# A change to a kernel

A Trainium2 kernel in raw Bass. Each change is traced through the code before it is run; then its result is given, and at the end why.

## The inputs

From the reference program:

~~~python
kernel_name = 'mk_conv_seq_d2_conv_nhwc384_r4_8acd6d'
~~~

The reference program's inputs, by name, type and shape:

~~~text
x: float32 [16, 16, 16, 96]
L0_conv_n1_g: float32 [96]
L0_conv_n1_b: float32 [96]
L0_conv_w_in: float32 [96, 192]
L0_conv_b_in: float32 [192]
L0_conv_k_conv: float32 [3, 3, 1, 192]
L0_conv_on_g: float32 [192]
L0_conv_on_b: float32 [192]
L0_conv_w_out: float32 [192, 96]
L0_conv_b_out: float32 [96]
L0_conv_n2_g: float32 [96]
L0_conv_n2_b: float32 [96]
L0_conv_w1: float32 [96, 384]
L0_conv_b1: float32 [384]
L0_conv_w2: float32 [384, 96]
L0_conv_b2: float32 [96]
L1_conv_norm1_scale: float32 [96]
L1_conv_norm1_bias: float32 [96]
L1_conv_Wu: float32 [96, 96]
L1_conv_bu: float32 [96]
L1_conv_Wg: float32 [96, 96]
L1_conv_bg: float32 [96]
L1_conv_A: float32 [96, 96]
L1_conv_norm2_scale: float32 [96]
L1_conv_norm2_bias: float32 [96]
L1_conv_mlp_w1: float32 [96, 384]
L1_conv_mlp_b1: float32 [384]
L1_conv_mlp_w2: float32 [384, 96]
L1_conv_mlp_b2: float32 [96]
~~~

## The kernel

This version passes the check below. Parts that the changes do not touch are left out, as marked.

~~~python
from contextlib import ExitStack
import concourse.bass as bass
from concourse import mybir
F32 = mybir.dt.float32
F32R = mybir.dt.float32r
ALU = mybir.AluOpType
ACT = mybir.ActivationFunctionType
IMAGES, SIDE, D = 16, 16, 96
INNER, HIDDEN, STEPS = 2 * D, 4 * D, 8
DECAY, GAIN = 0.6, 0.4
P = 128
TOKENS = SIDE * SIDE
TILES = IMAGES // 2
TILE = 2 * TOKENS
CHUNKS = TILE // P
HB = INNER - P
HJ = HIDDEN // P
ROW = SIDE + 2
IMG = (SIDE + 1) * ROW
BANK = 512
AT_A = BANK - IMG
# ... lines 22 to 32 stand in the diff
WO_COPIES = 5
L1_COPIES = 8
# ... lines 35 to 42 left out
def tile_known(t):
    return not isinstance(t, int) or 0 <= t < TILES
def peeled(i, k):
    return isinstance(i, int) and i == k
def is_last(t):
    return peeled(t, TILES - 1)
def wait(engine, sem, count):
    if not isinstance(count, int) or count > 0:
        engine.wait_ge(sem, count)
def build(nc, x, cols_d, rows_d, w0_d, w1_d, mix_d, ident_d, out):
    x_d = x.rearrange("(t i p) f -> t p i f", i=2, p=P)
    out_d = out.rearrange("(t i p) f -> t p i f", i=2, p=P)
    with ExitStack() as ctx:
        def sb(name, cols, dt=F32, rows=P):
            return ctx.enter_context(nc.sbuf_tensor(name, [rows, cols], dt))
# ... lines 58 to 61 left out
        bank = {b: ctx.enter_context(nc.psum_tensor(f"bank{b}", [P, 512], F32)) for b in (0, 1, 4, 5)}
        bank[2], bank[3] = pA[:, 0:BANK], pA[:, BANK:2 * BANK]
        bank[6], bank[7] = pM[:, 0:BANK], pM[:, BANK:2 * BANK]
        pB = bank[1]
        cols = sb("cols", len(COLS))
        rows = sb("rows", 3 * D)
# ... lines 68 to 70 left out
        ident = sb("ident", P)
# ... lines 72 to 77 left out
        wi_h, w1_h, m1_h, ug_h = (sb(n, c, F32R) for n, c in (
            ("wi_h", 384), ("w1_h", 384), ("m1_h", 384), ("ug_h", 2 * D)))
        wi_l, w1_l, m1_l, ug_l = (sb(n, c, F32R) for n, c in (
# ... lines 81 to 91 left out
            return cols[0:n, k:k + 1]
        x_all = sb("x_all", TILES * CHUNKS * D)
# ... lines 94 to 100 stand in the diff
        xc1, xc2 = (sb(f"xc{k}", TILE) for k in (1, 2))
        xh1, xh2, xh3, xh4 = (sb(f"xh{k}", TILE, F32R) for k in (1, 2, 3, 4))
        xl1, xl2, xl3, xl4 = (sb(f"xl{k}", TILE, F32R) for k in (1, 2, 3, 4))
# ... lines 104 to 107 left out
        mcA, mcB = sb("mcA", TILE), sb("mcB", TOKENS)
        xb, x2 = sb("xb", CHUNKS * D), sb("x2", CHUNKS * D)
        xr = sb("xr", CHUNKS * D)
        hid = sb("hid", HJ * TILE)
# ... lines 112 to 118 stand in the diff
            "w1_loaded", "ones_set", "pads_zero", "x_rows_set", "p_zero", "lhs_ready", "lhs_psum", "wi_ready",
            "onb_ready", "wo_psum", "wo_copied", "wo_ready", "brow_ready", "w1_high", "w1_low",
            "x_ones", "trx_first", "p_first_psum", "tap0_first", "conv_first",
            "lhs1_ready", "diag_act", "diag_dve", "diag_pool", "first_b_psum", "first_b_ready", "l1_psum", "l1_copied", "prep_high", "prep_low",
            "x_even_loaded", "x_odd_loaded", "bn1_step", "var1_ready", "ln1_step", "xn1_ready", "trx_done", "x1_split", "x1_lo",
            "p_psum", "tap0_done", "conv_step", "cT_done", "local_ready", "mix_done", "mixed_ready",
# ... lines 125 to 132 stand in the diff
        def x_tile(t):
            return x_all[:, bass.ts(t, CHUNKS * D)]
# ... lines 135 to 155 left out
        def ln2_bank(t):
            return bank[1 if is_last(t) else 6]
        def ln3_bank(t):
            return bank[1 if peeled(t, 0) else T_BANK]
# ... lines 160 to 174 stand in the diff
            return rec((0, 0, 1, 0, 1, 0, 1)[k], h)
# ... lines 176 to 199 left out
        def _(sp):
# ... lines 201 to 205 left out
            sp.dma_start(w0[0:D, 0:3 * P], w0_d[0:D, 0:3 * P]).then_inc(s["w_in_loaded"], 16)
            load_x(1)
            sp.wait_ge(*x_landed(1))
            sp.dma_start(w0[:, 3 * P:W0_EARLY], w0_d[:, 3 * P:W0_EARLY]).then_inc(s["w0_loaded"], 16)
            sp.dma_start(w0[:, W0_EARLY:], w0_d[:, W0_EARLY:]).then_inc(s["w0_rest_loaded"], 16)
            sp.dma_start(mix[:, :].rearrange("p (k n) -> p k n", k=2),
                         mix_d.rearrange("(k p) n -> p k n", p=P)).then_inc(s["mix_loaded"], 16)
            sp.dma_start(rows[:, :], rows_d.broadcast_to([P, 3 * D])).then_inc(s["rows_loaded"], 16)
            load_x(2)
# ... lines 215 to 223 stand in the diff
            sp.wait_ge(s["y_stored"], 16 * (TILES + 1))
        @block.gpsimd
        def _(pool):
# ... lines 227 to 241 left out
            def inverse_std(rs, var, step):
                pool.tensor_tensor(rs[:, :], var[:, :], power[:, :], ALU.pow).then_inc(step, 1)
# ... lines 244 to 249 left out
            def add_row(res, v, row, ready):
                pool.tensor_tensor(res.rearrange("p (k c) -> p k c", c=D),
                                   v.rearrange("p (k c) -> p k c", c=D),
                                   row.unsqueeze(1).broadcast_to([P, CHUNKS, D]), ALU.add).then_inc(ready, 1)
# ... lines 254 to 337 left out
                        pool.tensor_tensor(x_tile(e), xr[:, :], x_tile(e), ALU.add).then_inc(s["x3_ready"], 1)
# ... lines 339 to 346 left out
                    setup_w_out()
# ... lines 348 to 358 stand in the diff
            def head(i):
                if i == TILES - 2:
                    ln3_std(0)
                if i == TILES - 1:
                    ln3_std(1)
            def turn():
                add_q(0, 1)
# ... lines 366 to 384 stand in the diff
            act.dma_start(cols[:, :], cols_d).then_inc(s["cols_loaded"], 16)
            act.dma_start(ident[:, :], ident_d).then_inc(s["ident_loaded"], 16)
            def split_high(xc, xh, src, done):
                act.activation(xc, src, ACT.Copy).then_inc(done, 1)
                act.activation(xh, src, ACT.Copy).then_inc(done, 1)
# ... lines 390 to 442 left out
            def setup_m1_high():
                act.activation(m1_h[0:D, :], m1_f[0:D, :], ACT.Copy).then_inc(s["prep_high"], 1)
            def gelu0(g, banks, parts=range(HJ)):
                if 0 in parts:
                    wait(act, s["w2_done"], g)
                for j in parts:
                    act.wait_ge(s["hid_psum"], 3 * g + j + 1)
                    act.activation(hid[:, j * TILE:(j + 1) * TILE], bank[banks[j]][:, :], ACT.Gelu,
# ... lines 451 to 460 stand in the diff
                act.wait_ge(s["ln1_step"], n + 1)
                act.wait_ge(*x_landed(n))
                wait(act, s["trx_done"], n)
                xt = x_tile(n)
                for k in range(2 if peeled(n, 0) else CHUNKS):
                    act.activation(xn1[:, k * D:(k + 1) * D], xt[:, k * D:(k + 1) * D], ACT.Copy,
                                   scale=rs1[:, k:k + 1]).then_inc(s["xn1_ready"], 1)
# ... lines 468 to 577 left out
            def evac_gu(c):
                if tile_known(c):
                    g_bank, u_bank = gu_bank(c)
                    act.wait_ge(s["gu_psum"], 2 * c + 1)
                    wait(act, s["q_ready"], QS * (c - 1))
                    act.activation(th[c % 2][0:D, :], bank[g_bank][0:D, :], ACT.Tanh, bias=B["g_half"][0:D],
                                   scale=0.5).then_inc(s["gu_ready"], 1)
                    act.wait_ge(s["gu_psum"], 2 * c + 2)
                    act.activation(nu[c % 2][0:D, :], bank[u_bank][0:D, :], ACT.Identity,
                                   bias=B["u_neg_half"][0:D], scale=-0.5).then_inc(s["gu_ready"], 1)
            def scale_rows(xn, v, rs, ready, which=range(CHUNKS)):
                for k in which:
                    act.activation(xn[:, k * D:(k + 1) * D], v[:, k * D:(k + 1) * D], ACT.Copy,
                                   scale=rs[:, k:k + 1]).then_inc(ready, 1)
            def normalize3(f):
# ... lines 593 to 609 stand in the diff
                    if peeled(c, 1):
                        gelu0(TILES - 1, M1_BANK, (j,))
                        if j == HJ - 1:
                            act.preload_act_table(ACT.Gelu_apprx_tanh)
                    if tile_known(g):
                        if j == 0:
                            wait(act, s["m2_done"], g)
# ... lines 617 to 641 stand in the diff
                           ones[D:D + 1, :].unsqueeze(1).broadcast_to([1, CHUNKS, P]), ACT.Copy)\
# ... lines 643 to 645 left out
        def _(dve):
            def pairs(v):
                return [v[:, 2 * a * D:2 * (a + 1) * D].rearrange("p (j c) -> p c j", j=2) for a in range(2)]
            def stats(st, var, sources, width, eps, step, ready, t, between=lambda a: None):
                for a, v in enumerate(sources):
                    dve.bn_stats(st[:, 6 * a:6 * a + 6], v).then_inc(step, 1)
                between(0)
                dve.wait_ge(step, 2 * t + 2)
                between(1)
                dve.tensor_scalar(var[:, :], st[:, 2:12:3], 1.0 / width, eps, ALU.mult, ALU.add).then_inc(ready, 1)
# ... lines 656 to 679 left out
            def first_tap(h, k, ready, count, done):
                acc, src = first_views(k, h)
                dve.wait_ge(s[ready], count)
                dve.scalar_tensor_tensor(out=acc, in0=src, scalar=col(f"kA{k}"), in1=acc,
                                         op0=ALU.mult, op1=ALU.add).then_inc(s[done], 1)
            def residual3(e, psum):
                dve.wait_ge(s["x2b_ready"], e + 1)
# ... lines 687 to 696 stand in the diff
                    wait(dve, s["gu_psum"], 2 * f)
                    dve.tensor_tensor(xl3[0:D, :], ln3_bank(f)[0:D, :], xh3[0:D, :].bitcast(F32), ALU.subtract)\
# ... lines 699 to 705 stand in the diff
                wait(dve, s["hid1_psum"], 3 * m)
                for h in range(2):
# ... lines 708 to 719 stand in the diff
                if i == TILES - 1:
                    ln3_stats(1)
            def body0(i):
# ... lines 723 to 790 left out
                if tile_known(m):
# ... lines 792 to 796 left out
                    for k in range(CHUNKS):
                        at = 2 * (k % 2) + k // 2
# ... lines 799 to 804 left out
            def step(c, k, halves=(0, 1)):
                if tile_known(c):
                    if k in (0, 2) and 0 in halves:
                        wait(dve, s["hs_step"], 2 * c - 1 + k // 2)
                    for h in halves:
                        dve.wait_ge(s["step_done"], HALF_STEPS * c + 2 * k + h + 1)
                        dve.scalar_tensor_tensor(out=moved(c, k + 1)[0:D, half(h)], in0=th[c % 2][0:D, half(h)],
                                                 scalar=1.0, in1=step_bank(k, h), op0=ALU.add, op1=ALU.mult)\
                           .then_inc(s["q_ready"], 1)
            def first_h(c):
# ... lines 815 to 821 stand in the diff
                for h in range(2):
                    dve.wait_ge(s["q_ready"], QS * c + QS - 1 + h)
                    dve.tensor_tensor(h8[0:D, half(h)], hs[c % 2][0:D, half(h)], q[c % 2][0:D, half(h)], ALU.add)\
                       .then_inc(s["h8_ready"], 1)
            def turn():
                for k in range(4):
# ... lines 828 to 841 stand in the diff
                    wait(dve, s["ln4_step"], m)
                    for h in range(2):
                        dve.wait_ge(s["trh_done"], m + 1 + h)
                        dve.tensor_tensor(x4[:, chunks(h)], last_bank(h)[:, 0:2 * D], x_tile(m)[:, chunks(h)], ALU.add)\
                           .then_inc(s["x4_ready"], 1)
                        dve.wait_ge(s["x4_ready"], m + 1 + h)
                        dve.bn_stats(st4[:, 6 * h:6 * h + 6], pairs(x4)[h]).then_inc(s["bn4_step"], 1)
# ... lines 849 to 891 stand in the diff
            run(dve, body0, body1, turn, head)
        @block.tensor
        def _(pe):
            def wc0(name, lo=0, hi=None, n=P):
                a, b = W0[name]
                return w0[0:n, a + lo:b if hi is None else a + hi]
            def wc1(name, lo=0, hi=None, n=P):
                a, b = W1[name]
                return w1[0:n, a + lo:b if hi is None else a + hi]
            def setup_w_in():
# ... lines 902 to 904 left out
                pe.matmul(bank[5][0:D + 1, 0:P], lhs_bA[:, :], ident[:, :], start=False, stop=True,
                          skip_group_check=True)
                pe.matmul(bank[5][0:D + 1, P:P + HB], lhs_bB[0:HB, :], ident[0:HB, 0:HB], start=False, stop=True,
                          skip_group_check=True)
# ... lines 909 to 950 left out
            def setup2():
                pe.matmul(bank[7][0:D, 0:384], lhs_m1[0:D, :], wc1("m1", n=D), start=True, stop=True)\
                  .then_inc(s["l1_psum"], 1)
            def transposes(dst, src, done, parts=range(CHUNKS)):
                for k in parts:
# ... lines 956 to 966 stand in the diff
                return pe.matmul(dst, wl, xh, start=False, stop=last)
            def mlp1(g, j, psum):
                if j == 0:
                    pe.wait_ge(s["x2_split"], 2 * g + 2)
                    wait(pe, s["gelu_done"], 3 * g)
# ... lines 972 to 978 left out
            def mlp2(e, j, psum, parts=range(CHUNKS)):
                if 0 in parts:
                    pe.wait_ge(s["gelu_done"], 3 * e + max(j + 1, 2))
                for k in parts:
                    last = pe.matmul(psum[:, k * D:(k + 1) * D],
                                     hid[:, j * TILE + k * P:j * TILE + (k + 1) * P],
                                     wc0("w2", j * D, (j + 1) * D), start=(j == 0 and k == 0),
                                     stop=(j == HJ - 1), skip_group_check=True)
                if j == HJ - 1 and CHUNKS - 1 in parts:
                    last.then_inc(s["w2_done"], 1)
            def ln3_transposes(f, parts=range(CHUNKS)):
                if 0 in parts:
                    pe.wait_ge(s["xn3_ready"], 4 * f + 4)
                    if peeled(f, 0):
                        pe.wait_ge(s["conv_step"], conv_count(TILES - 1, 8, 1))
                    elif peeled(f, 1):
                        pe.wait_ge(s["gelu_done"], 3 * (TILES - 2) + 1)
                    else:
                        wait(pe, s["x4_ready"], f - 1)
                transposes(ln3_bank(f), xn3, s["tr3_done"], parts)
            def gu(f, k):
# ... lines 1000 to 1008 left out
            def ln2_transposes(g, parts=range(CHUNKS)):
                if 0 in parts:
# ... lines 1011 to 1014 left out
                    elif not is_last(g):
                        pe.wait_ge(s["gelu_done"], 3 * g)
                transposes(ln2_bank(g), xn2, s["tr2_done"], parts)
            def rec_step(c, k, halves=(0, 1)):
                if tile_known(c):
# ... lines 1020 to 1026 stand in the diff
            passes = ((wi_h, xh1), (wi_l, xh1), (wi_h, xl1))
            def w_in_wait(f, n):
# ... lines 1029 to 1205 left out
            def turn():
                last = TILES - 1
                rec_step(0, 0)
                mlp2(last - 1, 0, bank[7])
                rec_step(0, 1)
                mlp2(last - 1, 1, bank[7])
                rec_step(0, 2)
                ln3_transposes(1)
# ... lines 1214 to 1330 stand in the diff
    "s3": "L1_conv_norm1_scale", "c3": "L1_conv_norm1_bias", "bu": "L1_conv_bu", "bg": "L1_conv_bg",
    "s4": "L1_conv_norm2_scale", "c4": "L1_conv_norm2_bias"}
def kernel(**inputs):
# ... lines 1334 to 1354 left out
    rows = np.concatenate([a["L0_conv_b_out"], a["L0_conv_b2"], a["L1_conv_mlp_b2"]])[None, :]
# ... lines 1356 to 1369 left out
    at = np.arange(SIDE)
# ... lines 1371 to 1382 left out
~~~

## The check

Each version is built for the chip and then run in the instruction-level simulator with its race detector on. The run must end, and the outputs must be finite and agree with the reference within bounds. A version can fail by a data race, a semaphore race, a deadlock, NaN or inf, wrong values, a read of memory that it has not written, or a refusal by the build. The simulator fills memory that was never written with NaN and refuses most reads of bytes that still belong to an earlier tile.

## Change 1, to the kernel above

~~~diff
--- before.py
+++ after.py
@@ -22,11 +22,13 @@
 AT_B = ROW + 2
 TAPS = [(dy, dx) for dy in (-1, 0, 1) for dx in (-1, 0, 1)]
 EPS0, EPS1 = 1e-5, 1e-6
-QS = 2 * STEPS - 1
+QS = 2 * (STEPS - 1)
 HALF_STEPS = 2 * (STEPS - 1)
 T_BANK = 0
 V_BANK = 6
-M1_BANK = (V_BANK, 7, 1)
+M1_BANK = (7, 1, 0)
+M1_NEXT = (7, 1, 4)
+VIA_DRAM = 3
 M1_LAST = (2, 3, 1)
 REC_BANK = (4, 2, 5, 3)
 P_BANKS = 5
@@ -94,7 +96,7 @@
         st1, var1, rs1 = sb("st1", 12), sb("var1", 4), sb("rs1", 4)
         st2, var2, rs2, ng2 = sb("st2", 12), sb("var2", 4), sb("rs2", 4), sb("ng2", 4)
         stm, varm, rsm = sb("stm", 12), sb("varm", 4), sb("rsm", 4)
-        st3, var3, rs3 = sb("st3", 12), sb("var3", 4), sb("rs3", 4)
+        st3, var3, rs3 = sb("st3", 12 * TILES), sb("var3", 4 * TILES), sb("rs3", 4 * TILES)
         st4, var4, rs4 = sb("st4", 12), sb("var4", 4), sb("rs4", 4)
         power, minus = (sb(n, 4) for n in ("power", "minus"))
         xn1, xn2, xn3, xn4 = (sb(f"xn{k}", CHUNKS * D) for k in (1, 2, 3, 4))
@@ -112,7 +114,11 @@
         th, nu, hs, q = ([sb(f"{n}{k}", TILE) for k in range(2)] for n in ("th", "nu", "hs", "q"))
         q_one, q_three = sb("q_one", TILE), sb("q_three", TILE)
         h8 = sb("h8", TILE)
-        x4, x4b, y = sb("x4", CHUNKS * D), sb("x4b", CHUNKS * D), sb("y", CHUNKS * D)
+        x4, y = sb("x4", CHUNKS * D), sb("y", CHUNKS * D)
+        x4b = [sb(f"x4b{k}", CHUNKS * D) for k in range(2)]
+        blocks3, blocks4 = sb("blocks3", CHUNKS * D), sb("blocks4", CHUNKS * D)
+        xt3, xt4 = sb("xt3", TILE), sb("xt4", TILE)
+        moved3, moved4 = (nc.dram_tensor(f"moved{k}", (D, TILE), F32, kind="Internal").ap() for k in (3, 4))
         hid1 = sb("hid1", HJ * TILE)
         s = {n: sem(n) for n in (
             "cols_loaded", "ident_loaded", "w_in_loaded", "rows_loaded", "w0_loaded", "w0_rest_loaded", "mix_loaded",
@@ -125,8 +131,9 @@
             "bnm_step", "varm_ready", "lnm_step", "mtr_done", "mc_ready", "wout_done", "xb_ready", "x2_ready",
             "bn2_step", "var2_ready", "ln2_step", "xn2_ready", "x2b_ready", "tr2_done", "x2_split", "x2_lo",
             "hid_psum", "gelu_done", "w2_done", "xr_ready", "x3_ready",
+            "blocks3_done", "moved3_stored", "xt3_loaded", "blocks4_done", "moved4_stored", "xt4_loaded",
             "bn3_step", "var3_ready", "ln3_step", "xn3_ready", "tr3_done", "x3_split", "x3_lo", "gu_psum",
-            "gu_ready", "step_done", "q_ready", "hs_step", "h8_ready", "trh_done", "x4_ready",
+            "gu_ready", "step_done", "hs_first", "q_ready", "hs_step", "h8_ready", "trh_done", "x4_ready",
             "bn4_step", "var4_ready", "ln4_step", "xn4_ready", "x4b_ready", "tr4_done", "x4_split", "x4_lo",
             "hid1_psum", "gelu1_done", "m2_done", "y_ready", "y_stored")}
         block = ctx.enter_context(nc.Block())
@@ -160,15 +167,23 @@
         def w_out_bank(t):
             return bank[1 if t >= TILES - 1 else 0]
         def m1_bank(t, j):
-            return bank[(M1_LAST if is_last(t) else M1_BANK)[j]]
+            return bank[(M1_LAST if is_last(t) else M1_NEXT if t == TILES - 2 else M1_BANK)[j]]
         def last_bank(h):
             return bank[(T_BANK, 5)[h]]
         def x4_count(t):
             return t + 2 if is_last(t) else t + 1
+        def ln3_cols(v, t, w):
+            return v[:, w * t:w * (t + 1)]
+        def by_block(xn, k):
+            return xn[:, :].rearrange("p (b k j) -> p k b j", b=3, k=CHUNKS)[:, k]
+        def landed(xt):
+            return xt[0:D, :].rearrange("c (g k i) -> c g k i", g=4, k=CHUNKS)
+        def in_place(v):
+            return v[0:D, :].rearrange("c (k g i) -> c g k i", g=4, k=CHUNKS)
         def chunks(h):
             return slice(2 * h * D, 2 * (h + 1) * D)
         def gu_bank(t):
-            return (2, 3) if peeled(t, 0) else M1_BANK[1:]
+            return (2, 3) if peeled(t, 0) else (V_BANK, 1) if peeled(t, 1) else (7, 1)
         def moved(c, k):
             return {0: hs[c % 2], 1: q_one, 3: q_three}.get(k, q[c % 2])
         def step_bank(k, h):
@@ -215,9 +230,33 @@
             sp.dma_start(w1[:, :], w1_d).then_inc(s["w1_loaded"], 16)
             for t in range(3, TILES):
                 load_x(t)
-            for t in range(TILES - 1):
+            def store_blocks(blocks, moved, done, stored, loaded, a):
+                sp.wait_ge(s[done], a + 1)
+                wait(sp, s[loaded], 16 * a)
+                to = moved.rearrange("(b j) (g n) -> g j b n", b=3, g=4)
+                for g in range(4):
+                    sp.dma_start(to[g], blocks[32 * g:32 * (g + 1), :].rearrange("j (b n) -> j b n", b=3))\
+                      .then_inc(s[stored], 16)
+            def load_moved(xt, moved, stored, loaded, free, count, a):
+                sp.wait_ge(s[stored], 64 * (a + 1))
+                wait(sp, s[free], count)
+                sp.dma_start(xt[0:D, :], moved).then_inc(s[loaded], 16)
+            def store_y(t):
                 sp.wait_ge(s["y_ready"], t + 1)
                 sp.dma_start(out_d[t], y[:, :].rearrange("p (i f) -> p i f", i=2)).then_inc(s["y_stored"], 16)
+            for c in range(1, TILES + 1):
+                n, m, p = c + 2, c - 1, c - 3
+                if VIA_DRAM <= n < TILES:
+                    store_blocks(blocks3, moved3, "blocks3_done", "moved3_stored", "xt3_loaded", n - VIA_DRAM)
+                if tile_known(p):
+                    store_y(p)
+                if tile_known(m) and not is_last(m):
+                    store_blocks(blocks4, moved4, "blocks4_done", "moved4_stored", "xt4_loaded", m)
+                if VIA_DRAM <= n < TILES:
+                    load_moved(xt3, moved3, "moved3_stored", "xt3_loaded", "x3_lo", n if n > VIA_DRAM else 0, n - VIA_DRAM)
+                if tile_known(m) and not is_last(m):
+                    load_moved(xt4, moved4, "moved4_stored", "xt4_loaded", "x4_lo", m, m)
+            store_y(TILES - 2)
             for h in range(2):
                 sp.wait_ge(s["y_ready"], TILES + h)
                 sp.dma_start(out_d[TILES - 1][:, h, :], y[:, chunks(h)]).then_inc(s["y_stored"], 16)
@@ -348,11 +387,12 @@
             def ln3_std(n):
                 if tile_known(n):
                     pool.wait_ge(s["var3_ready"], n + 1)
-                    wait(pool, s["xn3_ready"], 4 * n)
-                    inverse_std(rs3, var3, s["ln3_step"])
+                    inverse_std(ln3_cols(rs3, n, 4), ln3_cols(var3, n, 4), s["ln3_step"])
+            def low_in_place(lo, v, hi):
+                return pool.tensor_tensor(in_place(lo), landed(v), in_place(hi).bitcast(F32), ALU.subtract)
             def add_q(c, k):
                 if tile_known(c):
-                    pool.wait_ge(s["q_ready"], QS * c + 2 * k + 1)
+                    pool.wait_ge(s["q_ready"], QS * c + 2 * k)
                     wait(pool, s["hs_step"], 2 * c + k // 2)
                     pool.tensor_tensor(hs[c % 2][0:D, :], hs[c % 2][0:D, :], moved(c, k)[0:D, :], ALU.add)\
                         .then_inc(s["hs_step"], 1)
@@ -366,19 +406,28 @@
                 add_q(0, 3)
                 body0(TILES + 1)
                 ln3_std(2)
+                ln3_std(3)
             def body1(i):
-                n, c, m = i + 2, i, i - 1
+                f, c, m, u = i + 1, i, i - 1, i - 2
+                if tile_known(u) and not is_last(u):
+                    pool.wait_ge(s["x4_split"], u + 1)
+                    wait(pool, s["hid1_psum"], 3 * u)
+                    low_in_place(xl4, xt4, xh4).then_inc(s["x4_lo"], 1)
                 if tile_known(m):
                     pool.wait_ge(s["var4_ready"], m + 1)
                     wait(pool, s["xn4_ready"], 4 * m)
                     inverse_std(rs4, var4, s["ln4_step"])
+                if tile_known(f) and f >= VIA_DRAM:
+                    pool.wait_ge(s["x3_split"], f + 1)
+                    wait(pool, s["gu_psum"], 2 * f)
+                    low_in_place(xl3, xt3, xh3).then_inc(s["x3_lo"], 1)
                 add_q(c, 1)
                 add_q(c, 3)
-                ln3_std(n)
                 if tile_known(m):
-                    wait(pool, s["y_ready"], m)
+                    wait(pool, s["y_ready"], m - 1)
                     pool.wait_ge(s["x4_ready"], x4_count(m))
-                    add_row(x4b[:, :], x4[:, :], rows[:, 2 * D:3 * D], s["x4b_ready"])
+                    add_row(x4b[m % 2][:, :], x4[:, :], rows[:, 2 * D:3 * D], s["x4b_ready"])
+                ln3_std(i + 3)
             run(pool, body0, body1, turn, head)
         @block.scalar
         def _(act):
@@ -451,10 +500,14 @@
                                    bias=B[f"b1_{j}"]).then_inc(s["gelu_done"], 1)
             def split3(f):
                 if tile_known(f):
-                    act.wait_ge(s["tr3_done"], f + 1)
                     wait(act, s["x3_lo"], f)
                     wait(act, s["gu_psum"], 2 * f)
-                    act.activation(xh3[0:D, :], ln3_bank(f)[0:D, :], ACT.Copy).then_inc(s["x3_split"], 1)
+                    if f < VIA_DRAM:
+                        act.wait_ge(s["tr3_done"], f + 1)
+                        act.activation(xh3[0:D, :], ln3_bank(f)[0:D, :], ACT.Copy).then_inc(s["x3_split"], 1)
+                    else:
+                        act.wait_ge(s["xt3_loaded"], 16 * (f - VIA_DRAM + 1))
+                        act.activation(in_place(xh3), landed(xt3), ACT.Copy).then_inc(s["x3_split"], 1)
             def normalize1(n):
                 if not tile_known(n):
                     return
@@ -593,17 +646,36 @@
                 if tile_known(f):
                     act.wait_ge(s["ln3_step"], f + 1)
                     act.wait_ge(s["x3_ready"], f + 1)
-                    wait(act, s["tr3_done"], f)
-                    scale_rows(xn3, x_tile(f), rs3, s["xn3_ready"])
+                    wait(act, s["tr3_done"], min(f, VIA_DRAM))
+                    if f < VIA_DRAM:
+                        scale_rows(xn3, x_tile(f), ln3_cols(rs3, f, 4), s["xn3_ready"])
+                    else:
+                        wait(act, s["blocks3_done"], f - VIA_DRAM)
+                        scale_blocks(xn3, x_tile(f), ln3_cols(rs3, f, 4), s["xn3_ready"])
+            def scale_blocks(xn, v, rs, ready):
+                for k in range(CHUNKS):
+                    act.activation(by_block(xn, k), v[:, k * D:(k + 1) * D].rearrange("p (b j) -> p b j", b=3), ACT.Copy,
+                                   scale=rs[:, k:k + 1]).then_inc(ready, 1)
             def normalize4(m):
                 if tile_known(m):
                     act.wait_ge(s["ln4_step"], m + 1)
                     act.wait_ge(s["x4_ready"], x4_count(m))
-                    wait(act, s["tr4_done"], m)
-                    scale_rows(xn4, x4, rs4, s["xn4_ready"], range(2) if is_last(m) else range(CHUNKS))
+                    wait(act, s["blocks4_done"], m)
+                    if is_last(m):
+                        scale_rows(xn4, x4, rs4, s["xn4_ready"], range(2))
+                    else:
+                        scale_blocks(xn4, x4, rs4, s["xn4_ready"])
+            def split4(u):
+                if tile_known(u) and not is_last(u):
+                    act.wait_ge(s["xt4_loaded"], 16 * (u + 1))
+                    wait(act, s["x4_lo"], u)
+                    wait(act, s["hid1_psum"], 3 * u)
+                    act.activation(in_place(xh4), landed(xt4), ACT.Copy).then_inc(s["x4_split"], 1)
             def turn():
                 split3(1)
                 body0(TILES + 1)
+                evac_gu(1)
+                normalize3(2)
             def body1(i):
                 f, c, m, g = i + 1, i, i - 1, i - 2
                 def gelu(j):
@@ -617,25 +689,21 @@
                         act.wait_ge(s["hid1_psum"], 3 * g + j + 1)
                         act.activation(hid1[:, j * TILE:(j + 1) * TILE], m1_bank(g, j)[:, :],
                                        ACT.Gelu_apprx_tanh, bias=B[f"m1_{j}"]).then_inc(s["gelu1_done"], 1)
-                evac_gu(c)
+                split4(g)
+                split3(f)
+                normalize3(i + 2)
                 gelu(0)
-                normalize3(f)
                 gelu(1)
+                normalize4(m)
                 gelu(2)
-                normalize4(m)
-                split3(f)
+                evac_gu(f)
                 if is_last(m):
                     wait(act, s["x4_lo"], m)
                     wait(act, s["hid1_psum"], 3 * m)
                     for h in range(2):
-                        act.wait_ge(s["tr4_done"], m + 1 + h)
+                        act.wait_ge(s["tr4_done"], 1 + h)
                         act.activation(xh4[0:D, half(h)], last_bank(h)[0:D, half(0)], ACT.Copy)\
                            .then_inc(s["x4_split"], 1)
-                elif tile_known(m):
-                    act.wait_ge(s["tr4_done"], m + 1)
-                    wait(act, s["x4_lo"], m)
-                    wait(act, s["hid1_psum"], 3 * m)
-                    act.activation(xh4[0:D, :], bank[T_BANK][0:D, :], ACT.Copy).then_inc(s["x4_split"], 1)
             act.preload_act_table(ACT.Gelu)
             act.wait_ge(s["ones_set"], 1)
             act.activation(xc1[D:D + 1, :].rearrange("p (k c) -> p k c", c=P),
@@ -687,10 +755,21 @@
                 dve.wait_ge(s["x3_ready"], e)
                 dve.wait_ge(s["w2_done"], e + 1)
                 dve.tensor_tensor(x_tile(e), psum[:, 0:384], x_tile(e), ALU.add).then_inc(s["x3_ready"], 1)
-            def ln3_stats(n, between=lambda h: None):
-                dve.wait_ge(s["x3_ready"], n + 1)
-                wait(dve, s["ln3_step"], n)
-                stats(st3, var3, pairs(x_tile(n)), D, EPS1, s["bn3_step"], s["var3_ready"], n, between)
+            def ln3_stats(n):
+                if tile_known(n):
+                    dve.wait_ge(s["x3_ready"], n + 1)
+                    stats(ln3_cols(st3, n, 12), ln3_cols(var3, n, 4), pairs(x_tile(n)), D, EPS1, s["bn3_step"],
+                          s["var3_ready"], n)
+            def turn_blocks3(n):
+                if tile_known(n) and n >= VIA_DRAM:
+                    dve.wait_ge(s["xn3_ready"], 4 * n + 4)
+                    wait(dve, s["moved3_stored"], 64 * (n - VIA_DRAM))
+                    dve.transpose(blocks3[:, :], xn3[:, :]).then_inc(s["blocks3_done"], 1)
+            def turn_blocks4(m):
+                if tile_known(m) and not is_last(m):
+                    dve.wait_ge(s["xn4_ready"], 4 * m + 4)
+                    wait(dve, s["moved4_stored"], 64 * m)
+                    dve.transpose(blocks4[:, :], xn4[:, :]).then_inc(s["blocks4_done"], 1)
             def ln3_low(f):
                 if tile_known(f):
                     dve.wait_ge(s["x3_split"], f + 1)
@@ -699,7 +778,8 @@
                        .then_inc(s["x3_lo"], 1)
             def ln4_last(m):
                 dve.wait_ge(s["ln4_step"], m + 1)
-                dve.wait_ge(s["tr4_done"], m)
+                dve.wait_ge(s["blocks4_done"], m)
+                dve.wait_ge(s["x4_lo"], m)
                 for k in (2, 3):
                     dve.tensor_scalar(xn4[:, k * D:(k + 1) * D], x4[:, k * D:(k + 1) * D], rs4[:, k:k + 1], None,
                                       ALU.mult).then_inc(s["xn4_ready"], 1)
@@ -708,12 +788,6 @@
                     dve.wait_ge(s["x4_split"], m + 1 + h)
                     dve.tensor_tensor(xl4[0:D, half(h)], last_bank(h)[0:D, half(0)], xh4[0:D, half(h)].bitcast(F32),
                                       ALU.subtract).then_inc(s["x4_lo"], 1)
-            def ln4_low(m):
-                if tile_known(m) and not is_last(m):
-                    dve.wait_ge(s["x4_split"], m + 1)
-                    wait(dve, s["hid1_psum"], 3 * m)
-                    dve.tensor_tensor(xl4[0:D, :], bank[T_BANK][0:D, :], xh4[0:D, :].bitcast(F32), ALU.subtract)\
-                       .then_inc(s["x4_lo"], 1)
             def head(i):
                 if i == TILES - 2:
                     ln3_stats(0)
@@ -815,7 +889,7 @@
                 dve.wait_ge(s["gu_ready"], 2 * c + 2)
                 wait(dve, s["h8_ready"], 2 * (c - 1))
                 dve.scalar_tensor_tensor(out=hs[c % 2][0:D, :], in0=th[c % 2][0:D, :], scalar=-1.0,
-                                         in1=nu[c % 2][0:D, :], op0=ALU.add, op1=ALU.mult).then_inc(s["q_ready"], 1)
+                                         in1=nu[c % 2][0:D, :], op0=ALU.add, op1=ALU.mult).then_inc(s["hs_first"], 1)
             def last_h(c):
                 wait(dve, s["trh_done"], c)
                 dve.wait_ge(s["hs_step"], 2 * c + 2)
@@ -828,14 +902,21 @@
                     step(0, k)
                 ln3_low(1)
                 step(0, 4)
+                ln3_stats(2)
                 residual3(TILES - 2, bank[7])
-                ln3_stats(2, between=lambda h: step(0, 5, [h]))
+                ln3_stats(3)
+                step(0, 5)
+                first_h(1)
                 step(0, 6)
                 last_h(0)
+            def store_sum(p):
+                dve.wait_ge(s["x4b_ready"], p + 1)
+                wait(dve, s["y_stored"], 16 * p)
+                dve.wait_ge(s["m2_done"], p + 1)
+                dve.tensor_tensor(y[:, :], bank[V_BANK][:, 0:384], x4b[p % 2][:, :], ALU.add).then_inc(s["y_ready"], 1)
             def body1(i):
-                n, f, c, m, g = i + 2, i + 1, i, i - 1, i - 2
-                if tile_known(c):
-                    first_h(c)
+                f, c, m, g, p = i + 1, i, i - 1, i - 2, i - 3
+                step(c, 0)
                 if is_last(m):
                     wait(dve, s["xn4_ready"], 4 * m)
                     wait(dve, s["x4b_ready"], m)
@@ -849,43 +930,44 @@
                     dve.wait_ge(s["bn4_step"], 2 * m + 2)
                     dve.tensor_scalar(var4[:, :], st4[:, 2:12:3], 1.0 / D, EPS1, ALU.mult, ALU.add)\
                        .then_inc(s["var4_ready"], 1)
+                    store_sum(p)
                     ln4_last(m)
-                elif tile_known(m):
+                    store_sum(g)
+                    return
+                if tile_known(m):
                     dve.wait_ge(s["trh_done"], m + 1)
                     wait(dve, s["xn4_ready"], 4 * m)
                     wait(dve, s["x4b_ready"], m)
                     dve.tensor_tensor(x4[:, :], bank[T_BANK][:, 0:384], x_tile(m), ALU.add)\
                        .then_inc(s["x4_ready"], 1)
+                step(c, 1)
+                if tile_known(m):
                     wait(dve, s["ln4_step"], m)
                     dve.wait_ge(s["x4_ready"], m + 1)
-                    stats(st4, var4, pairs(x4), D, EPS1, s["bn4_step"], s["var4_ready"], m,
-                          between=lambda h: step(c, 0, [h]))
-                else:
-                    step(c, 0)
-                step(c, 1)
+                    stats(st4, var4, pairs(x4), D, EPS1, s["bn4_step"], s["var4_ready"], m)
                 step(c, 2)
+                if peeled(f, 2):
+                    ln3_low(f)
+                turn_blocks3(i + 2)
+                if peeled(c, 2):
+                    residual3(TILES - 1, bank[V_BANK])
+                if tile_known(p):
+                    if is_last(g):
+                        dve.wait_ge(s["x4b_ready"], g + 1)
+                        wait(dve, s["y_stored"], 16 * g)
+                        for h in range(2):
+                            dve.wait_ge(s["m2_done"], g + 1 + h)
+                            dve.tensor_tensor(y[:, chunks(h)], bank[(V_BANK, 7)[h]][:, 0:2 * D],
+                                              x4b[g % 2][:, chunks(h)], ALU.add).then_inc(s["y_ready"], 1)
+                    else:
+                        store_sum(p)
                 step(c, 3)
-                ln3_low(f)
-                if tile_known(n):
-                    ln3_stats(n)
+                turn_blocks4(m)
                 step(c, 4)
-                if peeled(c, 1):
-                    residual3(TILES - 1, bank[V_BANK])
-                if is_last(g):
-                    dve.wait_ge(s["x4b_ready"], g + 1)
-                    wait(dve, s["y_stored"], 16 * g)
-                    for h in range(2):
-                        dve.wait_ge(s["m2_done"], g + 1 + h)
-                        dve.tensor_tensor(y[:, chunks(h)], bank[(V_BANK, 7)[h]][:, 0:2 * D], x4b[:, chunks(h)], ALU.add)\
-                           .then_inc(s["y_ready"], 1)
-                elif tile_known(g):
-                    dve.wait_ge(s["x4b_ready"], g + 1)
-                    wait(dve, s["y_stored"], 16 * g)
-                    dve.wait_ge(s["m2_done"], g + 1)
-                    dve.tensor_tensor(y[:, :], bank[V_BANK][:, 0:384], x4b[:, :], ALU.add)\
-                       .then_inc(s["y_ready"], 1)
+                ln3_stats(i + 3)
                 step(c, 5)
-                ln4_low(m)
+                if tile_known(f):
+                    first_h(f)
                 step(c, 6)
                 if tile_known(c):
                     last_h(c)
@@ -956,11 +1038,6 @@
                     last = pe.transpose(dst[0:D, k * P:(k + 1) * P], src[:, k * D:(k + 1) * D], ident[:, :])
                     if k == CHUNKS - 1:
                         last.then_inc(done, 1)
-            def last_three(dst, wh, wl, xh, xl):
-                pe.matmul(dst, wh, xh, start=True, stop=False)
-                pe.matmul(dst, wl, xh, start=False, stop=False)
-                pe.wait_ge(s["x4_lo"], TILES + 1)
-                return pe.matmul(dst, wh, xl, start=False, stop=True)
             def three_passes(dst, wh, wl, xh, xl, first=True, last=True):
                 pe.matmul(dst, wh, xh, start=first, stop=False)
                 pe.matmul(dst, wh, xl, start=False, stop=False)
@@ -1020,7 +1097,10 @@
                     if peeled(c, 0) and k == 0:
                         pe.wait_ge(s["mc_ready"], 2 * TILES)
                     for h in halves:
-                        pe.wait_ge(s["q_ready"], QS * c + max(2 * k + h, 1))
+                        if k == 0:
+                            pe.wait_ge(s["hs_first"], c + 1)
+                        else:
+                            pe.wait_ge(s["q_ready"], QS * c + 2 * k + h - 1)
                         pe.matmul(step_bank(k, h), a_half[0:D, :], moved(c, k)[0:D, half(h)],
                                   start=k not in (1, 3), stop=True, skip_group_check=True)\
                           .then_inc(s["step_done"], 1)
@@ -1214,117 +1294,119 @@
                 rec_step(0, 3)
                 ln2_transposes(last)
                 rec_step(0, 4)
+                gu(1, 0)
                 mlp2(last - 1, 2, bank[7])
-                rec_step(0, 5)
-                pe.wait_ge(s["x3_ready"], last)
-                gu(1, 0)
-                rec_step(0, 6)
                 pe.wait_ge(s["x2_split"], 2 * TILES)
                 gu(1, 1)
-            def ln4_transposes(m, parts=range(CHUNKS)):
-                if 0 in parts:
-                    pe.wait_ge(s["xn4_ready"], 4 * m + 4)
-                    pe.wait_ge(s["x4_ready"], x4_count(m))
-                    if tile_known(m + 2):
-                        pe.wait_ge(s["x3_lo"], m + 3)
-                if is_last(m):
-                    for k in range(CHUNKS):
-                        last = pe.transpose(last_bank(k // 2)[0:D, (k % 2) * P:(k % 2 + 1) * P],
-                                            xn4[:, k * D:(k + 1) * D], ident[:, :])
-                        if k % 2 == 1:
-                            last.then_inc(s["tr4_done"], 1)
-                else:
-                    transposes(bank[T_BANK], xn4, s["tr4_done"], parts)
+                rec_step(0, 5)
+                rec_step(0, 6)
+            def ln4_transposes(m):
+                pe.wait_ge(s["xn4_ready"], 4 * m + 4)
+                pe.wait_ge(s["x4_ready"], x4_count(m))
+                for k in range(CHUNKS):
+                    last = pe.transpose(last_bank(k // 2)[0:D, (k % 2) * P:(k % 2 + 1) * P],
+                                        xn4[:, k * D:(k + 1) * D], ident[:, :])
+                    if k % 2 == 1:
+                        last.then_inc(s["tr4_done"], 1)
+            def h_transposes(m):
+                if not tile_known(m):
+                    return
+                if peeled(m, 1):
+                    pe.wait_ge(s["gelu_done"], 3 * TILES)
+                elif m > 1:
+                    pe.wait_ge(s["gelu1_done"], 3 * (m - 1))
+                for k in range(CHUNKS):
+                    if k % 2 == 0:
+                        pe.wait_ge(s["h8_ready"], 2 * m + 1 + k // 2)
+                    dst = last_bank(k // 2)[:, (k % 2) * D:(k % 2 + 1) * D] if is_last(m) else \
+                        bank[T_BANK][:, k * D:(k + 1) * D]
+                    last = pe.transpose(dst, h8[0:D, k * P:(k + 1) * P], ident[0:D, 0:D])
+                    if k == CHUNKS - 1 or is_last(m) and k == 1:
+                        last.then_inc(s["trh_done"], 1)
             def body1(i):
-                f, c, m, g = i + 1, i, i - 1, i - 2
+                f, c, m, g, p = i + 1, i, i - 1, i - 2, i - 3
                 def m1(j):
-                    if j > 0 and tile_known(c):
-                        pe.wait_ge(s["gu_ready"], 2 * c + j)
+                    if j < 2 and tile_known(c):
+                        pe.wait_ge(s["gu_ready"], 2 * c + 1 + j)
+                    if j == 2 and tile_known(m) and not is_last(m):
+                        pe.wait_ge(s["x4_ready"], m + 1)
                     if peeled(c, 1):
+                        if j == 0:
+                            pe.wait_ge(s["x3_ready"], TILES - 1)
+                        if j == 2:
+                            pe.wait_ge(s["x3_lo"], VIA_DRAM)
                         mlp1(TILES - 1, j, bank[M1_BANK[j]])
                     if tile_known(g):
                         if j == 0 and is_last(g):
                             pe.wait_ge(s["x4_split"], TILES + 1)
                         elif j == 0:
+                            pe.wait_ge(s["x4_split"], g + 1)
+                        w = slice(P * j, P * (j + 1))
+                        dst = m1_bank(g, j)[:, :]
+                        pe.matmul(dst, m1_h[0:D, w], xh4[0:D, :], start=True, stop=False)
+                        pe.matmul(dst, m1_l[0:D, w], xh4[0:D, :], start=False, stop=False)
+                        if is_last(g):
+                            pe.wait_ge(s["x4_lo"], TILES + 1)
+                        elif j == 0:
                             pe.wait_ge(s["x4_lo"], g + 1)
-                            if peeled(g, 0):
-                                pe.wait_ge(s["x3_ready"], TILES)
-                            wait(pe, s["y_ready"], g)
-                        w = slice(P * j, P * (j + 1))
-                        passes4 = last_three if is_last(g) else three_passes
-                        passes4(m1_bank(g, j)[:, :], m1_h[0:D, w], m1_l[0:D, w],
-                                xh4[0:D, :], xl4[0:D, :]).then_inc(s["hid1_psum"], 1)
-                def m2(j, k):
-                    if peeled(c, 1):
-                        mlp2(TILES - 1, j, bank[V_BANK], [k])
-                    if is_last(g):
-                        if k == 0:
-                            pe.wait_ge(s["gelu1_done"], 3 * g + j + 1)
-                        if j == 0 and k == 0:
-                            pe.wait_ge(s["y_ready"], g)
-                        last = pe.matmul(bank[(V_BANK, 7)[k // 2]][:, (k % 2) * D:(k % 2 + 1) * D],
-                                         hid1[:, j * TILE + k * P:j * TILE + (k + 1) * P],
-                                         wc1("m2", j * D, (j + 1) * D), start=(j == 0 and k % 2 == 0),
-                                         stop=(j == HJ - 1), skip_group_check=True)
-                        if j == HJ - 1 and k % 2 == 1:
-                            last.then_inc(s["m2_done"], 1)
-                    elif tile_known(g):
-                        if k == 0:
-                            pe.wait_ge(s["gelu1_done"], 3 * g + j + 1)
-                        last = pe.matmul(bank[V_BANK][:, k * D:(k + 1) * D],
-                                         hid1[:, j * TILE + k * P:j * TILE + (k + 1) * P],
-                                         wc1("m2", j * D, (j + 1) * D), start=(j == 0 and k == 0),
-                                         stop=(j == HJ - 1), skip_group_check=True)
-                        if j == HJ - 1 and k == CHUNKS - 1:
-                            last.then_inc(s["m2_done"], 1)
+                        pe.matmul(dst, m1_h[0:D, w], xl4[0:D, :], start=False, stop=True).then_inc(s["hid1_psum"], 1)
+                def m2(u, *places):
+                    for at in places:
+                        j, k = at // CHUNKS, at % CHUNKS
+                        if u == -1:
+                            mlp2(TILES - 1, j, bank[V_BANK], [k])
+                        elif tile_known(u):
+                            if k == 0:
+                                pe.wait_ge(s["gelu1_done"], 3 * u + j + 1)
+                            if at == 0:
+                                if u == 0:
+                                    pe.wait_ge(s["x3_ready"], TILES)
+                                else:
+                                    pe.wait_ge(s["y_ready"], u)
+                            whole = not is_last(u)
+                            dst = bank[V_BANK][:, k * D:(k + 1) * D] if whole else \
+                                bank[(V_BANK, 7)[k // 2]][:, (k % 2) * D:(k % 2 + 1) * D]
+                            last = pe.matmul(dst, hid1[:, j * TILE + k * P:j * TILE + (k + 1) * P],
+                                             wc1("m2", j * D, (j + 1) * D), start=j == 0 and (k == 0 if whole else k % 2 == 0),
+                                             stop=(j == HJ - 1), skip_group_check=True)
+                            if j == HJ - 1 and (k == CHUNKS - 1 or not whole and k == 1):
+                                last.then_inc(s["m2_done"], 1)
+                if tile_known(g) and is_last(g):
+                    for j in range(HJ):
+                        m1(j)
+                    m2(g, *range(12))
+                    return
+                for h in range(2):
+                    rec_step(c, 0, [h])
+                    m2(p, 8 + h)
+                m2(p, 10, 11)
+                h_transposes(m)
+                rec_step(c, 1)
+                if peeled(f, 2):
+                    ln3_transposes(f)
                 m1(0)
-                if is_last(m):
-                    wait(pe, s["x4_lo"], m)
-                    for k in range(CHUNKS):
-                        if k % 2 == 0:
-                            pe.wait_ge(s["h8_ready"], 2 * m + 1 + k // 2)
-                        last = pe.transpose(last_bank(k // 2)[:, (k % 2) * D:(k % 2 + 1) * D],
-                                            h8[0:D, k * P:(k + 1) * P], ident[0:D, 0:D])
-                        if k % 2 == 1:
-                            last.then_inc(s["trh_done"], 1)
-                elif tile_known(m):
-                    wait(pe, s["x4_lo"], m)
-                    for k in range(CHUNKS):
-                        if k % 2 == 0:
-                            pe.wait_ge(s["h8_ready"], 2 * m + 1 + k // 2)
-                        last = pe.transpose(bank[T_BANK][:, k * D:(k + 1) * D], h8[0:D, k * P:(k + 1) * P],
-                                            ident[0:D, 0:D])
-                    last.then_inc(s["trh_done"], 1)
+                rec_step(c, 2)
                 m1(1)
-                rec_step(c, 0)
+                rec_step(c, 3)
                 m1(2)
-                rec_step(c, 1)
-                for k in range(CHUNKS):
-                    if tile_known(f):
-                        ln3_transposes(f, [k])
-                    m2(0, k)
                 for h in range(2):
-                    rec_step(c, 2, [h])
-                    m2(1, h)
+                    rec_step(c, 4, [h])
+                    m2(g, h)
+                if tile_known(f):
+                    pe.wait_ge(s["gelu1_done"] if g >= 0 else s["gelu_done"], 3 * (g % TILES) + 2)
+                    gu(f, 0)
+                m2(g, 2, 3)
+                if tile_known(f):
+                    gu(f, 1)
                 for h in range(2):
-                    rec_step(c, 3, [h])
-                    m2(1, 2 + h)
+                    rec_step(c, 5, [h])
+                    m2(g, 4 + h)
+                for h in range(2):
+                    rec_step(c, 6, [h])
+                    m2(g, 6 + h)
                 if is_last(m):
                     ln4_transposes(m)
-                for h in range(2):
-                    rec_step(c, 4, [h])
-                    m2(2, h)
-                for k in range(CHUNKS):
-                    if tile_known(m) and not is_last(m):
-                        ln4_transposes(m, [k])
-                    if k < 2:
-                        m2(2, 2 + k)
-                rec_step(c, 5)
-                if tile_known(f):
-                    gu(f, 0)
-                rec_step(c, 6)
-                if tile_known(f):
-                    gu(f, 1)
+                    m2(g, 8, 9, 10, 11)
             run(pe, body0, body1, turn)
 VECTORS = {
     "n1_g": "L0_conv_n1_g", "n1_b": "L0_conv_n1_b", "n2_g": "L0_conv_n2_g", "n2_b": "L0_conv_n2_b",
~~~

### Trace

1. Hunks in order.
- Constants: `QS` 15→14; `M1_BANK` (7,1,0), `M1_NEXT` (7,1,4), `VIA_DRAM` 3.
- `st3/var3/rs3` become per tile; `x4b` becomes two buffers; `blocks3/4`, `xt3/4` and DRAM `moved3/4` are new.
- New semaphores: blocks/moved/xt and `hs_first`.
- Bank and view helpers; `gu_bank(1)` is (6,1), later (7,1).
- SP: block stores, loads, y stores interleaved.
- Pool: `low_in_place`, `add_q` count, x4b parity, `ln3_std` moved.
- ACT: split3 from xt3, `scale_blocks`, `split4`, new order.
- DVE: `turn_blocks3/4`, `store_sum`, `first_h` moved to the end of the previous tile.
- PE: rec_step waits, turn order, body1 rebuilt, m2 spread over two trips.

2. Is the layout through DRAM right? `scale_blocks` writes channel 32b+j of chunk k at column 128b+32k+j. `dve.transpose` works in 32×32 blocks, as the Trainium skill's vector page states, so blocks[32g+j, 128b+32k+i] holds token partition 32g+i. The store puts it at moved[32b+j, 128g+32k+i]. `landed` reads (g k i) and `in_place` writes (k g i), column 128k+32g+i, which is chunk k, partition 32g+i. All 96×512 elements are written by four stores. Correct. The `landed` and `in_place` views have three free dims each, and the Pool subtract touches SBUF only, so PSUM is not involved.

3. DMA ordering. The skill's DMA page says one queue does not order two DMAs. The load waits `s[stored], 64 * (a + 1)`: four stores of 16 each, and batch a+1 cannot start before `blocks3_done`, which itself waits 64 per earlier batch, so only the full sum meets it. The next store waits `16 * a` of loaded. xt3 reload for n=4 waits x3_lo 4, after tile 3's Pool read; that read waits x3_split 4, so ACT's read is covered too. Ordered both ways.

4. Recurrence counts. Steps 0..6 by two halves give 14 = `QS`. `rec_step(c,1,[0])` waits 14c+1, half 0 of step 0; half 1 waits 14c+2. `add_q(c,1)` waits 14c+2, `add_q(c,3)` 14c+6: both halves of moved 1 and 3. `last_h` waits 14c+13+h. `evac_gu(c)` waits 14(c-1), so tile c-2 is finished with th[c%2]. Does `rec_step(c+1,0)` overwrite slot 0 while step(c,5) reads it? `first_h(f)` follows step(c,5) on DVE, a FIFO engine, and `hs_first` is its completion. Those counts agree.

5. The turn. PE: rec 0..2, ln3_transposes(1), rec 3, ln2_transposes(7), rec 4, gu(1,0) into bank 6, mlp2(6,2), x2_split 16, gu(1,1) into bank 1, rec 5, rec 6. DVE runs ln3_low(1) after step 3, so x3_lo 2 can come before gu(1,0). residual3(6) needs mlp2(6,2), which follows gu(1,0) only. step 5 needs rec 5, first_h(1) needs ACT evac_gu(1) after body0(9), and body0(9) gives x2_split. No cycle appears. Bank 6 occupants before: ln2 of tile 6 is covered by its split. Gelu banks of tile 6 and gu's own waits are left out; this remains partly unseen. split3(1) leads ACT's turn, after ACT's earlier body work.

6. Trip i=1 (c=1, f=2, m=0, g=-1). h_transposes(0) writes bank 0; h8_ready 1 follows ln3_low(1) on DVE, which waited x3_split 2, so both readers are done. ln3_transposes(2) waits x4_ready 1, after x4 has read bank 0. m1(0) into bank 7 waits gu_ready 3 and x3_ready 7 (residual3(6) has read bank 7); m1(1) into bank 1 waits gu_ready 4; m1(2) into bank 0 waits x3_lo 3. m2(-1) into bank 6: gu_ready 3 was waited. gu(2) into 7 and 1 waits gelu_done 3·7+2=23. mlp2(7) j=2 falls to the next trip as p=-1. DVE: turn_blocks3(3) waits xn3_ready 16, from normalize3(3) on ACT before gelu(0); turn_blocks4(0) waits normalize4(0), after gelu(1), whose matmul is issued before rec(1,3). No wait points backward.

7. Trip i=2 (g=0, p=-1). rec(2,0), then mlp2 j=2 with gelu_done 24, then h_transposes(1) waits 24 for bank 0. split4(0) waits xt4_loaded 16; SP's order store3(0), store4(0), load3, load4 needs blocks3_done 1 and blocks4_done 1, both set in trip 1. Pool x4_lo 1 follows before m1(0)'s last matmul. m1(2) in bank 0 waits x4_ready 2. residual3(7) on DVE precedes step 3; m2(0) at place 0 waits x3_ready 8. gu(3) waits gelu1_done 2, freeing 7 and 1. This trip drains.

8. Middle trip i=4. p=1: m2(1,8..11), then h_transposes(3) waits gelu1_done 6, tile 1 complete, which is bank 0's last reader. store_sum(1) waits y_stored 16; SP at c=3 does store_blocks3, store_y(0), store_blocks4(2), all fed from trip 3. m2(2) place 0 waits y_ready 2, produced by DVE before step 3. x4b[m%2] is overwritten after y_ready m-1, tile m-2's read. hid1 is rewritten after `m2_done` g, set at the trip's start.

9. Trip i=8 (m=7, g=6, p=5). h_transposes(7) into banks 0 and 5 waits gelu1_done 18 and h8_ready 15, 16; the recurrence is over. m1(6) uses 7, 1, 4, all read already. DVE: x4 halves, var4, store_sum(5) giving y_ready 6, then ln4_last. PE m2(6,0..7) needs y_ready 6 and gelu1_done 20; ln4_transposes needs xn4_ready 32 and x4_ready 9. ACT then waits tr4_done 1 and 2, which is right now that only the last tile increments it. DVE x4_lo reaches 7+2=9. m2(6,8..11) then store_sum(6); y_stored 96 comes from SP c=8.

10. Trip i=9. m1(7) in 2, 3, 1 waits x4_split 9 and x4_lo 9; bank 1 was freed by gelu1_done 20. m2(7) starts bank 6 at k=0 and bank 7 at k=2, so each start clears its own bank. m2_done 8, 9; y_ready 8, 9; y_stored ends at 16·9, matching `16 * (TILES + 1)`.

11. Removed waits. `ln3_std` loses its xn3_ready wait; rs3 has its own four columns per tile, as does var3, and st3 has its own twelve, so nothing is overwritten. normalize3 waits tr3_done min(f,3), and three transposes exist; from f=4 blocks3_done takes over. normalize4 waits blocks4_done m; ln4_last waits 7. No caller of `last_three` or `ln4_low` remains.

12. Space: blocks 3072, xt 4096, x4b 1536, st/var/rs 560 bytes per partition, about 9 KiB; the total cannot be formed from the printed lines.

13. Weighing: no printed wait is short, and no cycle was found. The riskiest new access is PE's reuse of bank 0 by h_transposes against late gelus, closed by `pe.wait_ge(s["gelu1_done"], 3 * (m - 1))`. Residual doubt: bank 6 in the turn, with gu's waits unseen, and SBUF space. The forecast is a pass.

Verdict before the run: it passes the check (chance of passing: 77 in 100).

### Result

The version passed the check. It also gave the right result on a Trainium2 chip.

## Why change 1 passed

A near version failed with a data race:

~~~text
RaceCondition: Single-core race (core 0)
READ(q0) without proper synchronization with prior op WRITE(q0) which is DVE instruction #271, but this READ is only synchronized with DVE instructions through #270.
Prior Instruction I-1811 : DVE TensorScalarPtr wait:S[step_done]>=13 out=[dt.float32@q0_set:[[512, 96], [1, 256]]] in=[dt.float32@th0_set:[[512, 96], [1, 256]], 1, dt.float32@pA_set:[[1024, 96], [1, 256]]] op0=AluOpType.add reverse0=False op1=AluOpType.mult reverse1=False apply_transpose=False is_tensor_scalar_addr=False is_scalar_tensor_tensor=True is_tensor_tensor_scan=False negate_second_output=False  update:S[q_ready]++1
[cut]
~~~

From that version to this one (the hunks that bear on the fault; one other is left out):

~~~diff
--- before.py
+++ after.py
@@ -23,5 +23,5 @@
 TAPS = [(dy, dx) for dy in (-1, 0, 1) for dx in (-1, 0, 1)]
 EPS0, EPS1 = 1e-5, 1e-6
-QS = 2 * STEPS - 1
+QS = 2 * (STEPS - 1)
 HALF_STEPS = 2 * (STEPS - 1)
 T_BANK = 0
@@ -393,5 +393,5 @@
             def add_q(c, k):
                 if tile_known(c):
-                    pool.wait_ge(s["q_ready"], QS * c + 2 * k + 1)
+                    pool.wait_ge(s["q_ready"], QS * c + 2 * k)
                     wait(pool, s["hs_step"], 2 * c + k // 2)
                     pool.tensor_tensor(hs[c % 2][0:D, :], hs[c % 2][0:D, :], moved(c, k)[0:D, :], ALU.add)\
@@ -890,5 +890,5 @@
                 wait(dve, s["h8_ready"], 2 * (c - 1))
                 dve.scalar_tensor_tensor(out=hs[c % 2][0:D, :], in0=th[c % 2][0:D, :], scalar=-1.0,
-                                         in1=nu[c % 2][0:D, :], op0=ALU.add, op1=ALU.mult).then_inc(s["q_ready"], 1)
+                                         in1=nu[c % 2][0:D, :], op0=ALU.add, op1=ALU.mult).then_inc(s["hs_first"], 1)
             def last_h(c):
                 wait(dve, s["trh_done"], c)
@@ -1098,5 +1098,8 @@
                         pe.wait_ge(s["mc_ready"], 2 * TILES)
                     for h in halves:
-                        pe.wait_ge(s["q_ready"], QS * c + max(2 * k + h, 1))
+                        if k == 0:
+                            pe.wait_ge(s["hs_first"], c + 1)
+                        else:
+                            pe.wait_ge(s["q_ready"], QS * c + 2 * k + h - 1)
                         pe.matmul(step_bank(k, h), a_half[0:D, :], moved(c, k)[0:D, half(h)],
                                   start=k not in (1, 3), stop=True, skip_group_check=True)\
~~~

The change moves `first_h(f)` ahead of `step(c, 6)`, so the next tile's opening op now falls among the current tile's steps. What keeps this right is that `first_h` increments `hs_first` and `QS` is 14. Only the fourteen half steps of a tile then raise `q_ready`, in DVE program order, and `QS * c + QS - 1 + h` in `last_h` means 13 and 14 for c=0: exactly the two halves of step 6.

In the near version `first_h` raised `q_ready` and `QS` was 15. Counting for tile 0: `first_h(0)` 1, steps 0 to 5 give 13, the moved `first_h(1)` 14, step 6 halves 15 and 16. `last_h(0)` waited for 14, which `first_h(1)` met.

The message fits: the prior write to `q0` waits `S[step_done]>=13`, which is 2·6+0+1, half 0 of step 6, DVE #271, and the read was ordered only through #270. That #270 is `first_h(1)` is likely, as the reader's instruction is cut.

The rule comes from code and message: a counted wait covers the intended writer only if the increments that can land ahead of that writer's cannot reach the count by themselves. The Trainium skill's vector page says that AWS's compiler treats a same-engine read after write as needing a semaphore. The passing version also ran right on the chip; no chip run of the near version is shown.

The trace in hindsight. Step 4 decided it: fourteen increments per tile, `last_h` at 14c+13+h, and `hs_first` kept apart. It did not say that moving `first_h` under the old count is what would break.

One clause is false. Step 5 says mlp2(6,2) "follows gu(1,0) only". On the PE queue it also follows `rec_step(0, 4)`, and `mlp2` waits `gelu_done` for 3·6+3 = 21. No cycle results.

The other recounted waits agree with the printed code. Step 5 rested on left-out lines for `body0` and `gu`, and step 12 could not total the space. The result settles that the build had room and that no race on bank 6 or deadlock was reported.

To carry over. When an increment is moved past others on a shared counting semaphore, recount each wait that names a position in that sequence, here `last_h`, even where the wait's own text stays unchanged.
